# A change to a kernel

A Trainium2 kernel in raw Bass. Each change is traced through the code before it is run; then its result is given, and at the end why.

## The inputs

From the reference program:

~~~python
kernel_name = 'mk_adj_preln_d4_adj_128_d39bb3'
~~~

The reference program's inputs, by name, type and shape:

~~~text
x: float32 [8192, 128]
adj: float32 [8192, 8192]
L0_gnn_t: float32 [1]
L0_gnn_alpha: float32 [1]
L0_gnn_W: float32 [128, 128]
L0_gnn_b: float32 [128]
L1_gnn_W: float32 [128, 128]
L2_gnn_W: float32 [128, 128]
L2_gnn_b: float32 [128]
L3_gnn_W: float32 [128, 128]
L3_gnn_b: float32 [128]
~~~

## The kernel

This version passes the check below. Parts that the changes do not touch are left out, as marked.

~~~python
import concourse.bass as bass
from concourse import mybir
from contextlib import ExitStack
P = 128
TPG = 4
GROUP = TPG * P
PIECE = 512
SLOTS = 4
TOPK = 32
PREFIX = 64
NEAR = 4
HALFK = 16
ROUNDS_ALL = TOPK // 8
LIST = 1 + 2 * HALFK
# ... lines 15 to 19 left out
NAT = 4
CT = 4
SGG = 2
LN_EPS = 1e-5
# ... lines 24 to 29 left out
AX = mybir.AxisListType
RMAX = bass.bass_isa.ReduceOp.max
FAR_BELOW = -3.0e38
class Steps:
    def __init__(self, engine, semaphore, carrier):
        self.engine, self.semaphore, self.carrier = engine, semaphore, carrier
        self.base, self.turn, self.per, self.k = 0, None, 0, 0
    def value(self, k):
        return self.base + k if self.turn is None else self.turn * self.per + (self.base + k)
    def mark(self, instruction):
        instruction.then_inc(self.semaphore, 1)
        self.k += 1
        return self.k
    def settle(self, k=None, tell=None):
        self.engine.wait_ge(self.semaphore, self.value(self.k if k is None else k))
        if tell is not None:
            self.engine.sem_inc(tell, 1)
        elif self.turn is not None:
            self.engine.sem_inc(self.carrier, 1)
    def link(self, instruction, tell=None):
        self.mark(instruction)
        self.settle(tell=tell)
    def enter(self, turn, per):
        self.base, self.turn, self.per, self.k = self.base + self.k, turn, per, 0
    def leave(self, turns):
        assert self.k == self.per, (self.k, self.per)
        self.base, self.turn, self.k = self.base + turns * self.per, None, 0
def build(nc, x, adj, alpha, w0, b0, w1, w2, b2, w3, b3, out):
    N = x.shape[0]
    NT = N // P
    NG = NT // TPG
    NPC = N // PIECE
    BPP = PIECE // P
    NP = NT // 2
    K4 = NPC // SLOTS
    NSG = NG // SGG
    TSG = TPG * SGG
    SGW = GROUP * SGG
    CHUNKS = NT // CT
    ROW = P + 1
# ... lines 70 to 76 stand in the diff
    KROWS = 2
    NEAR_STEPS = (2, 5, 8, 11, 13, 15)
    GBS = 6
    assert NPC % SLOTS == 0 and CT == BPP and NSG == 8 and NEAR * PIECE == 2 * SGW and sum(NEAR_IN + NEAR_AFTER) == NT
    x_v = x.rearrange("(t p) f -> p t f", p=P)
    out_v = out.rearrange("(t p) f -> p t f", p=P)
    adj_v = adj.rearrange("(g r p) (c x) -> g c p r x", p=P, r=TPG, x=PIECE)
    adj_rows = adj.rearrange("(t p) n -> t p n", p=P)
    HEAD = PREFIX + 1
# ... lines 86 to 92 left out
    with ctx:
        def sb(name, shape, dt=fp32):
# ... lines 95 to 99 left out
        X = sb("X", [P, NT, P])
        HB = sb("HB", [P, NT, ROW])
        H = HB[:, :, 0:P]
        GR = sb("GR", [P, NT, ROW])
        G = GR[:, :, 0:P]
        AGG = H
        D = sb("D", [P, 9 * 1024])
        PIECES = sb("PIECES", [P, max(SLOTS * TPG * PIECE, N)])
        ATS = sb("ATS", [P, NAT, 2 * GROUP])
        AT = [ATS[:, i, :] for i in range(NAT)]
        HT = sb("HT", [P, 2, GROUP])
        agg4 = sb("agg4", [P, TPG, P])
        wnat = agg4[:, 0:2, :]
        iota = sb("iota", [P, PIECE])
        e4 = sb("e4", [P, 2, TPG])
        junk_rows = sb("junk_rows", [P, P])
        ident = sb("ident", [P, P])
        W = [sb(f"W{i}", [P, P]) for i in range(4)]
        bias = sb("bias", [P, 3, P])
        alph = sb("alph", [P, 2])
        IDX = sb("IDX", [P, NT, LIST], u16)
        idx_now = [sb(f"idx_now{i}", [P, 1 + HALFK], u32) for i in range(2)]
        OWNM = sb("OWNM", [P, NT])
        own4 = sb("own4", [P, TPG])
        RS = sb("RS", [P, NT])
        DEN = sb("DEN", [P, NT])
        FLAGS = sb("FLAGS", [P, 3, NT])
        CTL = sb("CTL", [1, 4, NT], i32)
        sm = sb("sm", [P, 14, NT])
# ... lines 129 to 132 left out
        s4 = sb("s4", [P, 10, TPG])
# ... lines 134 to 136 left out
        nothing = sb("nothing", [P, 1 + HALFK])
# ... lines 138 to 141 left out
        eps_col = sb("eps_col", [P, 1])
        pieces = [PIECES[:, i * TPG * PIECE:(i + 1) * TPG * PIECE].rearrange("p (r x) -> p r x", r=TPG)
# ... lines 144 to 162 left out
        CW = NPC * 8
        at = [0]
        def part(n):
            at[0] += n
# ... lines 167 to 173 stand in the diff
        zcum = part(TPG * PREFIX).rearrange("p (r k) -> p r k", r=TPG)
        ones = part(PREFIX)
        top = part(TPG * TOPK).rearrange("p (r k) -> p r k", r=TPG)
        topm = part(TPG * TOPK).rearrange("p (r k) -> p r k", r=TPG)
        topd = part(TPG * TOPK).rearrange("p (r k) -> p r k", r=TPG)
        KEY = [part(TPG * PIECE).rearrange("p (r x) -> p r x", r=TPG) for _ in range(NKEY)]
        psT = [pb(f"psT{i}", [P, 2 * GROUP]) for i in range(2)]
        psU = pb("psU", [P, 2 * GROUP])
        psA, psN = psU[:, 0:GROUP], psU[:, GROUP:2 * GROUP]
# ... lines 183 to 188 stand in the diff
            return (psA, psN)[h][:, 0:2 * ROW].rearrange("p (r f) -> p r f", f=ROW)
        junk_tile = junk_rows[:, :]
        banks = [[psT[i][:, 0:GROUP], psT[i][:, GROUP:2 * GROUP], (psA, psN)[i]] for i in range(2)]
        def acc(i, r):
# ... lines 193 to 208 left out
        pick_step = sem("pick_step")
        act_step = sem("act_step")
        piece_loaded = [sem(f"piece_loaded{i}") for i in range(SLOTS)]
# ... lines 212 to 229 left out
        from_act = sem("from_act")
# ... lines 231 to 244 left out
        pj_taken = sem("pj_taken")
# ... lines 246 to 276 left out
        HALF = [slice(0, NT // 2), slice(NT // 2, NT)]
        UNITS = NG
        STORED = 16 * (PAIRS // NAT)
        def pause(count):
            for _ in range(count):
                yield
# ... lines 283 to 288 stand in the diff
            return 16 * (NG * K4 + q // SLOTS + 1)
        @block.sync
        def _(sp):
            sp.dma_start(X[:, :, :], x_v).then_inc(s_load, 16)
            sp.dma_start(wnat[:, 0, :], w0).then_inc(s_load, 16)
            sp.dma_start(wnat[:, 1, :], w2).then_inc(s_load, 16)
            sp.dma_start(W[1][:, :], w1).then_inc(s_load, 16)
            sp.dma_start(W[3][:, :], w3).then_inc(s_load, 16)
            for n, b in enumerate((b0, b2, b3)):
                sp.dma_start(bias[:, n, :], b.partition_broadcast(P)).then_inc(s_load, 16)
            sp.dma_start(alph[:, 0:1], alpha.partition_broadcast(P)).then_inc(s_load, 16)
# ... lines 300 to 306 left out
                        sp.sem_inc(carrier["sp"], 1)
# ... lines 308 to 312 left out
            def store_pairs(n):
                for K in (2 * n, 2 * n + 1):
                    sp.wait_ge(pair_copied, K + 1)
                    sp.dma_start(turned[K // NP, K % NP, :, :], AT[K % NAT]).then_inc(pair_stored[K % NAT], 16)
            for n in range(NPIECES):
                if n >= SLOTS:
                    store_pairs(n - SLOTS)
                    sp.wait_ge(pair_transposed, 2 * (n - SLOTS + 1))
                    sp.wait_ge(masked, 2 * (n - SLOTS + 1))
                    if (n - SLOTS) % NPC == 0:
                        sp.wait_ge(scanned, 2 * (n - SLOTS) + 1)
                sp.dma_start(pieces[n % SLOTS], adj_v[n // NPC, n % NPC, :, :, :]).then_inc(piece_loaded[n % SLOTS], 16)
# ... lines 325 to 335 left out
                        sp.sem_inc(carrier["sp"], 1)
                        sp.dma_start(ring[0][:, 0, :], base_v[bass.ds(t, 1), :, :]).then_inc(extra_loaded, 16)
                        sp.wait_ge(extra_reduced, t + 1)
                        sp.sem_inc(carrier["sp"], 1)
                        sp.dma_start(base_v[bass.ds(t, 1), :, :], GB[:, 0, :]).then_inc(extra_stored, 16)
                        sp.wait_ge(extra_stored, t * 16 + 16)
                        sp.sem_inc(carrier["sp"], 1)
# ... lines 343 to 359 left out
            for k in range(2):
                sp.wait_ge(x_done, k + 1)
                sp.dma_start(out_v[:, HALF[k], :], X[:, HALF[k], :]).then_inc(s_out, 16)
            sp.wait_ge(s_out, 32)
        @block.gpsimd
        def _(pool):
            pool.memset(ident[:, :], 0.0).then_inc(s_ident, 1)
            pool.wait_ge(s_ident, 1)
            pool.affine_select(out=ident[:, :], in_=ident[:, :], compare_op=ALU.not_equal, fill=1.0,
                               base=0, pattern=[[-1, P]], channel_multiplier=1).then_inc(ident_ready, 1)
            pool.iota(own4[:, :], [[P, TPG]], base=1, channel_multiplier=1,
                      allow_small_or_imprecise_dtypes=True).then_inc(ident_ready, 1)
            pool.iota(iota[:, :], [[1, PIECE]], base=1, channel_multiplier=0,
                      allow_small_or_imprecise_dtypes=True).then_inc(ident_ready, 1)
            pool.memset(nothing[:, :], float(PREFIX)).then_inc(extra_constants, 1)
            pool.memset(IDXG[:, :, :], PREFIX).then_inc(extra_constants, 1)
            pool.wait_ge(extra_constants, 2)
# ... lines 377 to 383 stand in the diff
                    key = KEY[n % NKEY][:, r, :]
                    if r % KROWS == 0:
                        pool.wait_ge(masked, 2 * n + r // KROWS + 1)
                    pool.tensor_tensor(key, key, iota[:, :], ALU.mult).then_inc(keyed, 1)
            pool.wait_ge(flags_ready, 1)
            pool.partition_all_reduce(FLAGR[:, :, :].rearrange("p a t -> p (a t)"),
                                      FLAGS[:, :, :].rearrange("p a t -> p (a t)"), P, RMAX)\
# ... lines 391 to 440 left out
        def _(pe):
# ... lines 442 to 444 left out
            nc.tensor.transpose(psX[:, P:2 * P], wnat[:, 1, :], ident[:, :]).then_inc(weights_transposed, 1)
            def project(n, w):
                with pe.Fori(0, NG // 2) as i:
                    for h in range(2):
                        pe.wait_ge(staged, i * 2 + (n * NG + h + 1))
                        for r in range(TPG):
                            last = nc.tensor.transpose(psT[h][:, r * P:(r + 1) * P],
                                                       AT[h][:, r * P:(r + 1) * P], ident[:, :])
                        last.then_inc(stage_read, 1)
                    for h, ps in enumerate((psX, psY)):
                        pe.wait_ge(hT_copied, i * 2 + (n * NG + h + 1))
                        pe.wait_ge(proj_out, i * 2 + (n * NG + h + 1))
                        for r in range(TPG):
                            last = nc.tensor.matmul(ps[:, r * P:(r + 1) * P],
                                                    AT[h][:, GROUP + r * P:GROUP + (r + 1) * P], W[w][:, :],
                                                    start=True, stop=True)
                        last.then_inc(projected, 1)
            def turn_pair(K):
                n, h = K // 2, K % 2
                if h == 0:
                    pe.wait_ge(piece_loaded[n % SLOTS], 16 * (n // SLOTS + 1))
                if K >= 2:
                    pe.wait_ge(pair_copied, K - 1)
                for b in range(2):
                    x0 = h * 2 * P + b * P
                    for r in range(TPG):
                        last = nc.tensor.transpose(psT[h][:, b * GROUP + r * P:b * GROUP + (r + 1) * P],
                                                   pieces[n % SLOTS][:, r, x0:x0 + P], ident[:, :])
                last.then_inc(pair_transposed, 1)
            def add_pair(K):
                g, k = K // NP, K % NP
                pe.wait_ge(pair_copied, K + 1)
                if g and k == 0:
                    pe.wait_ge(agg_copied, g)
                for b in range(2):
                    j = 2 * k + b
                    for r in range(TPG):
                        last = nc.tensor.matmul(sum4(r), AT[K % NAT][:, b * GROUP + r * P:b * GROUP + (r + 1) * P],
                                                HB[:, j, :], start=(j == 0 and r % 2 == 0),
                                                stop=(j == NT - 1 and r % 2 == 1))
# ... lines 485 to 501 stand in the diff
                turn_pair(0)
                pe.wait_ge(pass_ready, 1)
                for K in range(PAIRS):
                    if K + 1 < PAIRS:
                        turn_pair(K + 1)
                    add_pair(K)
# ... lines 508 to 517 stand in the diff
                for r in range(TPG):
                    last = nc.tensor.transpose(psX[:, r * P:(r + 1) * P], AGG[:, u * TPG + r, :], ident[:, :])
                last.then_inc(pj_turned, 1)
            def project_h2(u):
                pe.wait_ge(pj_copied, UNITS + u + 1)
                pe.wait_ge(pj_taken, UNITS + u)
                if u == SGG:
                    pe.wait_ge(prefix_ready, 1)
                for r in range(TPG):
                    last = nc.tensor.matmul(psY[:, r * P:(r + 1) * P], HT[:, u % 2, r * P:(r + 1) * P], W[2][:, :],
                                            start=True, stop=True)
                last.then_inc(pj_out, 1)
            def turn_prefix():
                pe.wait_ge(pj_taken, UNITS + 1)
# ... lines 532 to 534 left out
            def turn_prefix_back():
                pe.wait_ge(pj_taken, UNITS + SGG)
                pe.wait_ge(prefix_scanned, 1)
                nc.tensor.transpose(psY[0:PREFIX, P:2 * P], pfx[:, 1, :], ident[:, :]).then_inc(prefix_n, 1)
            def turned_pass():
                pe.wait_ge(pair_copied, PAIRS)
                pe.wait_ge(agg_copied, NG)
                for s in range(NSG):
                    for k in range(NP):
                        q = s * NP + k
                        pe.wait_ge(piece_loaded[q % SLOTS], loaded(q))
# ... lines 546 to 551 left out
                        for b in range(2):
                            j = 2 * k + b
                            for r in range(TSG):
                                last = nc.tensor.matmul(acc(s % 2, r), wide[q % SLOTS][:, b, r * P:(r + 1) * P],
                                                        GR[:, j, :], start=(j == 0 and opens(r)),
                                                        stop=(j == NT - 1 and closes(r)))
                        last.then_inc(piece_multiplied, 1)
                        if s == 0:
                            first, end = PREPS[-1]
                            for u in range(first, end):
# ... lines 562 to 568 stand in the diff
                                if k == k0 + 2 * (u % 2):
                                    turn_h2(u)
                                if k == k0 + 1 + 2 * (u % 2):
                                    project_h2(u)
# ... lines 573 to 579 left out
            def chunk_products():
                for c in range(CHUNKS):
                    pe.wait_ge(tiles_made, (c + 1) * CT)
                    for s in range(NSG):
# ... lines 584 to 586 left out
                        for kk in range(2):
                            q = PIECES_L1 + 2 * m + kk
                            pe.wait_ge(piece_loaded[q % SLOTS], loaded(q))
                            for b in range(2):
# ... lines 591 to 595 left out
                                for r in range(TSG):
                                    last = nc.tensor.matmul(acc(m % 2, r), wide[q % SLOTS][:, b, r * P:(r + 1) * P],
                                                            Hc[c % 2][:, jj, :], start=(jj == 0 and opens(r)),
                                                            stop=(jj == CT - 1 and closes(r)))
                            last.then_inc(piece_multiplied, 1)
            def project_out():
                for u in range(NG):
                    pe.wait_ge(out_scaled, u // (NG // 2) + 1)
# ... lines 604 to 624 left out
        def _(act):
# ... lines 626 to 630 left out
            def job(out, in_, func, **kw):
                wait_job()
                nc.scalar.activation(out, in_, func, **kw).then_inc(from_act, 1)
            def project(n):
                with act.Fori(0, NG // 2) as i:
                    for h in range(2):
                        act.wait_ge(stage_read, i * 2 + (n * NG + h + 1 + 2))
                        act.wait_ge(projected, i * 2 + (n * NG + h + 1))
# ... lines 639 to 641 left out
            def copy_pair(K):
                act.wait_ge(pair_transposed, K + 1)
                if K >= NAT:
                    act.wait_ge(pair_used, K - NAT + 1)
                    act.wait_ge(pair_stored[K % NAT], 16 * (K // NAT))
                nc.scalar.activation(AT[K % NAT], psT[K % 2][:, :], ACT.Copy).then_inc(pair_copied, 1)
            def mask(K):
                n, rows = K // 2, slice(K % 2 * KROWS, (K % 2 + 1) * KROWS)
                act.wait_ge(piece_loaded[n % SLOTS], 16 * (n // SLOTS + 1))
                if n >= NKEY:
                    act.wait_ge(scanned, K - 2 * NKEY + 1)
                nc.scalar.activation(KEY[n % NKEY][:, rows, :], pieces[n % SLOTS][:, rows, :], ACT.Sign)\
                    .then_inc(masked, 1)
            def copy_sums(g):
# ... lines 656 to 658 left out
                for h in range(2):
                    t = g * TPG + 2 * h
                    nc.scalar.activation(RS[:, t:t + 2], sum4_rows(h)[:, :, P], ACT.Copy)
                    last = nc.scalar.activation(agg4[:, 2 * h:2 * h + 2, :], sum4_rows(h)[:, :, 0:P], ACT.Copy,
# ... lines 663 to 670 stand in the diff
                yield from pause(10)
                wait_job()
                for t in tiles:
# ... lines 674 to 683 stand in the diff
                    if t % TPG == TPG - 1:
                        u = t // TPG
                        act.wait_ge(pj_turned, u + 1)
# ... lines 687 to 692 stand in the diff
                wait_job()
                for t in tiles:
# ... lines 695 to 704 stand in the diff
            def adjacency_pass():
                prep = iter(())
                for K in range(PAIRS):
                    g, k = K // NP, K % NP
                    copy_pair(K)
                    mask(K)
                    if g and k == 0:
                        copy_sums(g - 1)
                        for first, end in PREPS:
                            if end == g:
# ... lines 715 to 727 left out
            def take_sums(s):
                act.wait_ge(piece_multiplied, SLOTS + (s + 1) * NP)
                for r in range(TSG):
                    t = s * TSG + r
                    st.mark(nc.scalar.activation(junk_tile, acc(s % 2, r)[:, 0:P], ACT.Square,
                                                 accum_out=sm[:, 2, t:t + 1]))
                    st.settle()
                for n, (first, end) in enumerate(SPANS):
                    ts = slice(s * TSG + first, s * TSG + end)
                    nc.scalar.activation(DEN[:, ts], acc_rows(s % 2, n)[:, :, P], ACT.Copy)
                    last = nc.scalar.activation(AGG[:, ts, :], acc_rows(s % 2, n)[:, :, 0:P], ACT.Copy)
                last.then_inc(sg_copied, 1)
            def l1_rows(s):
                first, end = s, s + 1
# ... lines 742 to 873 left out
        def _(dve):
# ... lines 875 to 878 left out
            def S(k, ts=slice(0, NT)):
                return sm[:, k, ts]
            def tell_act(n=1):
                asked[0] += n
                dve.sem_inc(for_act, n)
            def answered():
                dve.wait_ge(from_act, asked[0])
# ... lines 886 to 888 left out
            def by_row(a, n=NT):
                return a.unsqueeze(2).to_broadcast([P, n, P])
# ... lines 891 to 910 left out
            def artanh_asks(y, ts=slice(0, NT)):
                a, q = S(12, ts), S(11, ts)
                link(v.tensor_scalar(q, y, -1.0, 1.0, ALU.mult, ALU.add))
                link(v.reciprocal(q, q))
                link(v.scalar_tensor_tensor(a, y, 1.0, q, ALU.add, ALU.mult))
                tell_act()
            def artanh_ends(out, y, ts=slice(0, NT)):
                q, y2, m = S(11, ts), S(10, ts), S(9, ts)
                link(v.tensor_tensor(y2, y, y, ALU.mult))
                link(v.tensor_scalar(q, y2, 1.0 / 13, None, ALU.mult))
                for k in (11, 9, 7, 5, 3):
                    link(v.scalar_tensor_tensor(q, q, 1.0 / k, y2, ALU.add, ALU.mult))
                link(v.scalar_tensor_tensor(q, q, 1.0, y, ALU.add, ALU.mult))
                link(v.tensor_scalar(m, y, 0.25, None, ALU.is_lt))
                answered()
                link(v.scalar_tensor_tensor(q, S(13, ts), -0.5, q, ALU.mult, ALU.add))
                link(v.tensor_tensor(q, q, m, ALU.mult))
                link(v.scalar_tensor_tensor(out, S(13, ts), 0.5, q, ALU.mult, ALU.add))
# ... lines 929 to 931 left out
            def project(n, src, dest):
                def stage(i, h):
                    dve.wait_ge(stage_read, i * 2 + (n * NG + h + 1))
                    dve.sem_inc(carrier["dve"], 1)
                    v.tensor_copy(AT[h][:, 0:GROUP], tiles_of(src, i * 2 + h)).then_inc(staged, 1)
                def take(i, h, g):
                    dve.wait_ge(projected, i * 2 + (n * NG + h + 1 + 2))
                    dve.sem_inc(carrier["dve"], 1)
                    ps = (psX, psY)[h][:, :].rearrange("p (r f) -> p r f", f=P)
                    v.tensor_copy(g, ps).then_inc(proj_out, 1)
                for h in range(2):
                    stage(0, h)
                with dve.Fori(0, NG // 2 - 1) as i:
                    for h in range(2):
                        stage(i + 1, h)
                    for h in range(2):
                        take(i, h, tiles_of(dest, i * 2 + h))
# ... lines 949 to 978 stand in the diff
                pk.settle()
                yield
# ... lines 981 to 991 stand in the diff
                        for r in range(TPG):
                            pk.mark(v.max(top[:, r, to + rd * 8:to + rd * 8 + 8], keys[:, r, part_of]))
                        pk.settle()
                        yield
                        if rd + 1 < HALFK // 8:
                            for r in range(TPG):
                                pk.mark(v.match_replace(keys[:, r, part_of], top[:, r, to + rd * 8:to + rd * 8 + 8],
# ... lines 999 to 1050 stand in the diff
                     tell=x_updated)
# ... lines 1052 to 1112 stand in the diff
                for n in range(NPIECES):
                    g, c = n // NPC, n % NPC
                    if c == 0:
                        if g:
                            for _ in picks:
# ... lines 1118 to 1120 left out
                            for first, end in PREPS:
                                if end == g:
                                    for _ in prep:
                                        pass
# ... lines 1125 to 1131 stand in the diff
                        for r in range(h * KROWS, (h + 1) * KROWS):
                            last = v.max(cand[g % 2][:, r, c, :], KEY[n % NKEY][:, r, :])
                        last.then_inc(scanned, 1)
                    for _ in range(2):
# ... lines 1136 to 1150 left out
            def general_form():
                STEPS = 3 * ROUNDS_ALL + 5
                any_general = dve.value_load(CTL[0:1, 3, 0:1], min_val=0, max_val=1)
                with dve.If(any_general > 0):
                    ge = Steps(dve, general_step, carrier["dve"])
                    with dve.Fori(0, NT) as t:
# ... lines 1157 to 1159 left out
                        with dve.If(general > 0):
                            ge.enter(t, STEPS)
                            row = D[:, 0:N]
# ... lines 1163 to 1235 left out
            def l1_rows(s):
# ... lines 1237 to 1239 left out
                def T(k):
                    return S(k, ts)
# ... lines 1242 to 1311 left out
                for u in range(2 * first, 2 * end):
                    dve.wait_ge(pj_out, UNITS + u + 1)
                    v.tensor_tensor(AGG[:, u * TPG:(u + 1) * TPG, :], psY[:, :].rearrange("p (r f) -> p r f", f=P),
                                    group_bias(1), ALU.add).then_inc(pj_taken, 1)
                if first == 0:
                    dve.wait_ge(prefix_copied, 1)
                    link(v.tensor_tensor_scan(pfx[:, 1, :], pfx[:, 0, :], pfx[:, 0, :], FAR_BELOW, ALU.max, ALU.max),
                         tell=prefix_scanned)
# ... lines 1320 to 1331 left out
            def add_sums(c, s):
                m = c * NSG + s
                dve.wait_ge(piece_multiplied, SLOTS + PIECES_L1 + 2 * (m + 1))
                if c:
                    dve.wait_ge(sums_added, m - NSG + 1)
                for n, (first, end) in enumerate(SPANS):
                    sums = GR[:, s * TSG + first:s * TSG + end, :]
                    if c == 0:
                        last = v.tensor_copy(sums, acc_rows(m % 2, n))
                    else:
                        last = v.tensor_tensor(sums, acc_rows(m % 2, n), sums, ALU.add)
                last.then_inc(sums_added, 1)
            pk = Steps(dve, pick_step, carrier["dve"])
            dve.sem_inc(row_used, 1)
            link(v.memset(eps_col[:, :], LN_EPS))
            link(v.memset(HB[:, :, P], 1.0))
            dve.wait_ge(s_load, LOADS)
            dve.wait_ge(ident_ready, 3)
            dve.wait_ge(extra_constants, 3)
            link(v.tensor_scalar(alph[:, 1:2], alph[:, 0:1], -1.0, 1.0, ALU.mult, ALU.add))
            layernorm()
# ... lines 1353 to 1358 stand in the diff
            link(v.tensor_scalar(ctlf[:, 2, :], FLAGR[0:1, 2, :], 0.0, None, ALU.is_gt))
            link(v.tensor_scalar(ctlf[:, 3, :], ctlf[:, 2, :], float(HALFK), None, ALU.mult))
            for k in range(2):
                link(v.tensor_tensor(ctlf[:, k, :], FLAGR[0:1, k, :], ctlf[:, 3, :], ALU.max))
                link(v.tensor_scalar(CTL[:, k, :], ctlf[:, k, :], 1.0, float(HALFK), ALU.max, ALU.min))
            link(v.tensor_copy(CTL[:, 2, :], ctlf[:, 2, :]))
            link(v.tensor_reduce(CTL[:, 3, 0:1], ctlf[:, 2, :], AX.X, ALU.max), tell=ctl_ready)
# ... lines 1366 to 1442 left out
~~~

## The check

Each version is built for the chip and then run in the instruction-level simulator with its race detector on. The run must end, and the outputs must be finite and agree with the reference within bounds. A version can fail by a data race, a semaphore race, a deadlock, NaN or inf, wrong values, a read of memory that it has not written, or a refusal by the build. The simulator fills memory that was never written with NaN and refuses most reads of bytes that still belong to an earlier tile. The race detector takes semaphore waits and drains, with what follows from them, as order. Queue order serves between TensorE's matmuls and transposes, except in the row-tile case below; on another engine it does not order a compute instruction's write after an earlier compute instruction's read, whatever the distance. It also counts as data races, when nothing orders them, two engines on one PSUM bank and 32-partition quadrant, reads included; two matmuls from different row tiles of one tiling mode into one bank and quadrant; and two Pool instructions in which different Q7 cores both read or both write the same 16 partitions, the cores being counted from each operand's start partition. A wait on an engine's compute instruction covers its earlier compute instructions. Most reads of SBUF or PSUM bytes last written under another tensor's name are refused, padding included.

## Change 1, to the kernel above

~~~diff
--- before.py
+++ after.py
@@ -70,7 +70,8 @@
     SPANS = [(0, 3), (3, 6), (6, 8)]
     NEAR_IN = [0, 0, 6, 6, 6, 6, 6, 2]
     NEAR_AFTER = [0, 4, 6, 6, 6, 6, 4, 0]
-    PREPS = [(0, 4), (4, 7), (7, 10), (10, 13), (13, 16)]
+    PREPS = [(0, 3), (3, 6), (6, 9), (9, 12), (12, 16)]
+    UNIT_GAP = 12
     PAIRS = NG * NP
     NPIECES = NG * NPC
     NKEY = 3
@@ -167,7 +168,7 @@
             assert at[0] <= D.shape[1]
             return D[:, at[0] - n:at[0]]
         cand = [part(TPG * CW).rearrange("p (r c e) -> p r c e", r=TPG, e=8) for _ in range(2)]
-        cbase = part(NPC)
+        cbase = part(TPG * NPC)
         pos = part(TPG * CW).rearrange("p (r c e) -> p r c e", r=TPG, e=8)
         keys = part(TPG * CW).rearrange("p (r k) -> p r k", r=TPG)
         zero = part(TPG * PREFIX).rearrange("p (r k) -> p r k", r=TPG)
@@ -183,6 +184,16 @@
         psX = pb("psX", [P, GROUP])
         psY = pb("psY", [P, GROUP])
         halves = [psN, psA]
+        scratch = [0]
+        def narrow(n):
+            scratch[0] += n
+            assert scratch[0] <= psY.shape[1]
+            return psY[:, scratch[0] - n:scratch[0]]
+        s4p = narrow(10 * TPG).rearrange("p (k r) -> p k r", r=TPG)
+        e4p = narrow(2 * TPG).rearrange("p (k r) -> p k r", r=TPG)
+        basep = narrow(TPG * NPC)
+        ownp = narrow(TPG)
+        smp = narrow(14 * 12).rearrange("p (k t) -> p k t", t=12)
         def sum4(r):
             return (psA, psN)[r // 2][:, (r % 2) * ROW:(r % 2 + 1) * ROW]
         def sum4_rows(h):
@@ -283,6 +294,8 @@
         FULL_A = 16 * (1 + HALFK)
         FULL_B = 16 * HALFK
         PIECES_L1 = NSG * NP
+        def prep_rows(first, end):
+            return sm[:, :, 0:(end - first) * TPG] if end == NG else smp[:, :, 0:(end - first) * TPG]
         def tiles_of(A, g):
             return A[:, bass.ds(g * TPG, TPG)]
         def loaded(q):
@@ -377,7 +390,7 @@
             pool.memset(pfxn[PREFIX:HEAD, :], FAR_BELOW).then_inc(extra_constants, 1)
             pool.wait_ge(pass_ready, 1)
             pool.memset(ones, 1.0).then_inc(pick_constants, 1)
-            pool.iota(cbase, [[PIECE, NPC]], base=0, channel_multiplier=0,
+            pool.iota(cbase, [[0, TPG], [PIECE, NPC]], base=0, channel_multiplier=0,
                       allow_small_or_imprecise_dtypes=True).then_inc(pick_constants, 1)
             for n in range(NPIECES):
                 for r in range(TPG):
@@ -485,17 +498,19 @@
                 last.then_inc(pair_used, 1)
             def turn_h1(u, b):
                 pe.wait_ge(h1_ready, b + 1)
-                if u:
+                if u and b < len(PREPS) - 1:
+                    pe.wait_ge(pj_taken, u)
+                elif u:
                     pe.wait_ge(pj_copied, u)
                 for r in range(TPG):
                     last = nc.tensor.transpose(psX[:, r * P:(r + 1) * P], G[:, u * TPG + r, :], ident[:, :])
                 last.then_inc(pj_turned, 1)
-            def project_h1(u):
+            def project_h1(u, b):
                 pe.wait_ge(pj_copied, u + 1)
                 if u:
                     pe.wait_ge(pj_taken, u)
                 for r in range(TPG):
-                    last = nc.tensor.matmul(psY[:, r * P:(r + 1) * P], HT[:, u % 2, r * P:(r + 1) * P], W[1][:, :],
+                    last = nc.tensor.matmul((psX if b < len(PREPS) - 1 else psY)[:, r * P:(r + 1) * P], HT[:, u % 2, r * P:(r + 1) * P], W[1][:, :],
                                             start=True, stop=True)
                 last.then_inc(pj_out, 1)
             def adjacency_pass():
@@ -508,10 +523,10 @@
                     for b, (first, end) in enumerate(PREPS[:-1]):
                         turned_from = end * NP + 20 + 2 * (end - first)
                         for u in range(first, end):
-                            if K == turned_from + 4 * (u - first):
+                            if K == turned_from + UNIT_GAP * (u - first):
                                 turn_h1(u, b)
-                            if K == turned_from + 4 * (u - first) + 6:
-                                project_h1(u)
+                            if K == turned_from + UNIT_GAP * (u - first) + 5:
+                                project_h1(u, b)
             def turn_h2(u):
                 pe.wait_ge(h2_ready, u + 1)
                 pe.wait_ge(pj_copied, UNITS + u)
@@ -562,7 +577,7 @@
                                 if k == 9 + 2 * (u - first):
                                     turn_h1(u, len(PREPS) - 1)
                                 if k == 10 + 2 * (u - first):
-                                    project_h1(u)
+                                    project_h1(u, len(PREPS) - 1)
                         if s:
                             k0 = 20 if s <= 2 else 24
                             for u in range(2 * (s - 1), 2 * s):
@@ -663,8 +678,8 @@
                                                 scale=alph[:, 0:1])
                 last.then_inc(agg_copied, 1)
             def prepare(first, end):
+                tiles = range(first * TPG, end * TPG)
                 ts = slice(first * TPG, end * TPG)
-                tiles = range(first * TPG, end * TPG)
                 def square(row, t):
                     st.mark(nc.scalar.activation(junk_tile, G[:, t, :], ACT.Square, accum_out=sm[:, row, t:t + 1]))
                     st.settle()
@@ -674,10 +689,10 @@
                     square(0, t)
                     if t % 2:
                         yield
-                st.settle(tell=from_act)
-                yield from pause(5)
-                job(sm[:, 1, ts], sm[:, 0, ts], ACT.Sqrt)
-                yield from pause(5)
+                st.settle()
+                nc.scalar.activation(sm[:, 1, ts], sm[:, 0, ts], ACT.Sqrt, scale=1.0 / P, bias=eps_col[:, :])\
+                    .then_inc(from_act, 1)
+                yield from pause(9)
                 wait_job()
                 for t in tiles:
                     square(2, t)
@@ -687,6 +702,8 @@
                         if u >= 2:
                             act.wait_ge(pj_out, u - 1)
                         nc.scalar.activation(HT[:, u % 2, :], psX[:, :], ACT.Copy).then_inc(pj_copied, 1)
+                        if end < NG:
+                            yield from pause(UNIT_GAP - TPG)
                     yield
                 st.settle(tell=from_act)
                 yield from pause(8)
@@ -695,10 +712,9 @@
                     square(3, t)
                     if t % 2:
                         yield
-                st.settle(tell=from_act)
-                yield from pause(6)
-                job(sm[:, 2:4, ts], sm[:, 2:4, ts], ACT.Sqrt)
-                yield from pause(6)
+                st.settle()
+                nc.scalar.activation(sm[:, 7:9, ts], sm[:, 2:4, ts], ACT.Sqrt).then_inc(from_act, 1)
+                yield from pause(7)
                 job(sm[:, 13, ts], sm[:, 12, ts], ACT.Ln)
                 yield from pause(8)
                 job(sm[:, 5, ts], sm[:, 5, ts], ACT.Tanh)
@@ -949,30 +965,34 @@
                 for h in range(2):
                     take(NG // 2 - 1, h, dest[:, (NG - 2 + h) * TPG:(NG - 1 + h) * TPG, :])
                 dve.wait_ge(proj_out, (n + 1) * NG + 2)
+            def small_of(g):
+                return s4p if g < NG - 1 else s4
             def pick(g):
                 found = cand[g % 2]
+                sp = small_of(g)
                 cf, pf = [a.rearrange("p r c e -> p (r c e)") for a in (found, pos)]
-                base = cbase.unsqueeze(2).to_broadcast([P, NPC, 8])
+                base = basep if g < NG - 1 else cbase
                 kf = keys.rearrange("p r k -> p (r k)")
                 posk = pos.rearrange("p r c e -> p r (c e)")
                 near, far = slice(0, NEAR * 8), slice(NEAR * 8, CW)
                 lists = ((near, 0), (far, HALFK))
                 for r in range(TPG):
                     pk.mark(v.tensor_tensor_scan(zcum[:, r, :], ones, zero[:, r, :], 0.0, ALU.mult, ALU.add))
-                pk.mark(v.tensor_scalar(s4[:, 5, :], s4[:, 6, :], 0.0, None, ALU.is_lt))
+                pk.mark(v.tensor_scalar(sp[:, 5, :], sp[:, 6, :], 0.0, None, ALU.is_lt))
                 pk.settle()
                 yield
-                for r in range(TPG):
-                    pk.mark(v.tensor_tensor(keys[:, r, :].rearrange("p (c e) -> p c e", e=8), found[:, r, :, :], base,
-                                            ALU.add))
+                pk.mark(v.tensor_tensor(kf.rearrange("p (k e) -> p k e", e=8), cf.rearrange("p (k e) -> p k e", e=8),
+                                        base.unsqueeze(2).to_broadcast([P, TPG * NPC, 8]), ALU.add))
+                pk.mark(v.tensor_scalar(own4[:, :], ownp if g < NG - 1 else own4[:, :],
+                                        float(g * GROUP) if g < NG - 1 else float(GROUP), None, ALU.add))
                 pk.mark(v.tensor_scalar(pf, cf, 0.0, None, ALU.is_gt))
                 pk.settle()
                 yield
-                pk.mark(v.tensor_reduce(s4[:, 0, :], found[:, :, :, 7], AX.X, ALU.max))
+                pk.mark(v.tensor_reduce(sp[:, 0, :], found[:, :, :, 7], AX.X, ALU.max))
                 pk.mark(v.tensor_tensor(kf, kf, pf, ALU.mult))
                 pk.settle()
                 yield
-                pk.mark(v.tensor_reduce(s4[:, 1, :], posk, AX.X, ALU.add))
+                pk.mark(v.tensor_reduce(sp[:, 1, :], posk, AX.X, ALU.add))
                 for r in range(2):
                     pk.mark(v.scalar_tensor_tensor(keys[:, r, :], keys[:, r, :], own4[:, r:r + 1], keys[:, r, :],
                                                    ALU.not_equal, ALU.mult))
@@ -981,11 +1001,10 @@
                 for r in range(2, TPG):
                     pk.mark(v.scalar_tensor_tensor(keys[:, r, :], keys[:, r, :], own4[:, r:r + 1], keys[:, r, :],
                                                    ALU.not_equal, ALU.mult))
-                pk.mark(v.tensor_scalar(s4[:, 2, :], s4[:, 1, :], -1.0, float(TOPK), ALU.mult, ALU.add))
+                pk.mark(v.tensor_scalar(sp[:, 2, :], sp[:, 1, :], -1.0, float(TOPK), ALU.mult, ALU.add))
                 pk.settle()
                 yield
                 pk.mark(v.tensor_scalar(pf, kf, 0.0, None, ALU.is_gt))
-                pk.mark(v.tensor_scalar(own4[:, :], own4[:, :], float(GROUP), None, ALU.add))
                 pk.settle()
                 for rd in range(HALFK // 8):
                     for part_of, to in lists:
@@ -999,52 +1018,52 @@
                                                         keys[:, r, part_of], 0.0))
                             pk.settle()
                             yield
-                pk.mark(v.tensor_reduce(s4[:, 7, :], posk[:, :, near], AX.X, ALU.add))
-                pk.mark(v.tensor_reduce(s4[:, 8, :], posk[:, :, far], AX.X, ALU.add))
+                pk.mark(v.tensor_reduce(tiles_of(FLAGS[:, 0, :], g), posk[:, :, near], AX.X, ALU.add))
+                pk.mark(v.tensor_reduce(sp[:, 8, :], posk[:, :, far], AX.X, ALU.add))
                 pk.settle()
                 yield
-                pk.mark(v.tensor_tensor(zcum, zcum, s4[:, 2, :].unsqueeze(2).to_broadcast([P, TPG, PREFIX]), ALU.is_lt))
+                pk.mark(v.tensor_tensor(zcum, zcum, sp[:, 2, :].unsqueeze(2).to_broadcast([P, TPG, PREFIX]), ALU.is_lt))
                 pk.mark(v.tensor_scalar(topm, top, 0.0, None, ALU.is_gt))
-                pk.mark(v.tensor_scalar(s4[:, 4, :], s4[:, 0, :], 0.0, None, ALU.is_gt))
+                pk.mark(v.tensor_scalar(s4[:, 4, :], sp[:, 0, :], 0.0, None, ALU.is_gt))
                 pk.settle()
                 yield
-                pk.mark(v.tensor_reduce(s4[:, 3, :], zcum, AX.X, ALU.add))
-                pk.mark(v.scalar_tensor_tensor(s4[:, 4, :], s4[:, 1, :], float(TOPK) - 0.5, s4[:, 4, :], ALU.is_gt, ALU.max))
-                pk.mark(v.tensor_tensor(s4[:, 9, :], s4[:, 7, :], s4[:, 8, :], ALU.max))
+                pk.mark(v.tensor_reduce(sp[:, 3, :], zcum, AX.X, ALU.add))
+                pk.mark(v.scalar_tensor_tensor(s4[:, 4, :], sp[:, 1, :], float(TOPK) - 0.5, s4[:, 4, :], ALU.is_gt, ALU.max))
+                pk.mark(v.tensor_tensor(s4[:, 9, :], tiles_of(FLAGS[:, 0, :], g), sp[:, 8, :], ALU.max))
                 pk.settle()
                 yield
-                pk.mark(v.scalar_tensor_tensor(s4[:, 5, :], s4[:, 9, :], HALFK + 0.5, s4[:, 5, :], ALU.is_gt, ALU.max))
-                pk.mark(v.tensor_copy(tiles_of(FLAGS[:, 0, :], g), s4[:, 7, :]))
-                pk.mark(v.tensor_copy(tiles_of(FLAGS[:, 1, :], g), s4[:, 8, :]))
+                pk.mark(v.scalar_tensor_tensor(sp[:, 5, :], s4[:, 9, :], HALFK + 0.5, sp[:, 5, :], ALU.is_gt, ALU.max))
+                pk.mark(v.tensor_copy(tiles_of(FLAGS[:, 1, :], g), sp[:, 8, :]))
                 pk.settle()
                 yield
-                pk.mark(v.tensor_tensor(tiles_of(FLAGS[:, 2, :], g), s4[:, 4, :], s4[:, 5, :], ALU.max))
-                pk.mark(v.tensor_tensor(s4[:, 7, :], s4[:, 1, :], s4[:, 7, :], ALU.subtract))
-                slot0 = s4[:, 3, :].unsqueeze(2).to_broadcast([P, TPG, TOPK])
+                pk.mark(v.tensor_tensor(tiles_of(FLAGS[:, 2, :], g), s4[:, 4, :], sp[:, 5, :], ALU.max))
+                pk.mark(v.tensor_tensor(s4[:, 7, :], sp[:, 1, :], tiles_of(FLAGS[:, 0, :], g), ALU.subtract))
+                slot0 = sp[:, 3, :].unsqueeze(2).to_broadcast([P, TPG, TOPK])
                 pk.mark(v.scalar_tensor_tensor(topd, top, float(PREFIX), slot0, ALU.add, ALU.subtract))
                 pk.settle()
                 yield
-                pk.mark(v.tensor_tensor(s4[:, 7, :], s4[:, 7, :], s4[:, 8, :], ALU.subtract))
+                pk.mark(v.tensor_tensor(sp[:, 7, :], s4[:, 7, :], sp[:, 8, :], ALU.subtract))
                 pk.mark(v.tensor_tensor(topd, topd, topm, ALU.mult))
                 pk.settle()
                 yield
-                pk.mark(v.tensor_scalar(tiles_of(OWNM, g), s4[:, 7, :], -1.0, -FAR_BELOW, ALU.add, ALU.mult))
+                pk.mark(v.tensor_scalar(tiles_of(OWNM, g), sp[:, 7, :], -1.0, -FAR_BELOW, ALU.add, ALU.mult))
                 pk.mark(v.tensor_tensor(tiles_of(IDX[:, :, 1:LIST], g), topd, slot0, ALU.add))
-                pk.mark(v.tensor_copy(tiles_of(IDX[:, :, 0], g), s4[:, 3, :]))
+                pk.mark(v.tensor_copy(tiles_of(IDX[:, :, 0], g), sp[:, 3, :]))
                 pk.settle()
             def update(g):
                 ts = slice(g * TPG, (g + 1) * TPG)
                 yield from pause(2)
                 dve.wait_ge(agg_copied, g + 1)
-                link(v.tensor_scalar(e4[:, 0, :], RS[:, ts], alph[:, 0:1], alph[:, 1:2], ALU.mult, ALU.add))
-                link(v.tensor_scalar(e4[:, 1, :], e4[:, 0, :], 0.0, None, ALU.is_equal))
-                link(v.tensor_tensor(e4[:, 0, :], e4[:, 0, :], e4[:, 1, :], ALU.add))
-                link(v.reciprocal(e4[:, 0, :], e4[:, 0, :]))
-                link(v.tensor_scalar(e4[:, 1, :], e4[:, 1, :], -1.0, 1.0, ALU.mult, ALU.add))
-                link(v.tensor_tensor(e4[:, 0, :], e4[:, 0, :], e4[:, 1, :], ALU.mult))
+                link(v.tensor_scalar(e4p[:, 0, :], RS[:, ts], alph[:, 0:1], alph[:, 1:2], ALU.mult, ALU.add))
+                mark(v.tensor_scalar(e4[:, 0, :], e4p[:, 0, :], 0.0, None, ALU.is_equal))
+                mark(v.tensor_scalar(e4[:, 1, :], e4p[:, 0, :], 0.0, None, ALU.not_equal))
+                settle()
+                link(v.tensor_tensor(e4p[:, 0, :], e4p[:, 0, :], e4[:, 0, :], ALU.add))
+                link(v.reciprocal(e4p[:, 0, :], e4p[:, 0, :]))
+                link(v.tensor_tensor(e4p[:, 0, :], e4p[:, 0, :], e4[:, 1, :], ALU.mult))
                 link(v.scalar_tensor_tensor(agg4[:, :, :], H[:, ts, :], alph[:, 1:2], agg4[:, :, :], ALU.mult, ALU.add))
                 yield
-                link(v.tensor_tensor(agg4[:, :, :], agg4[:, :, :], by_row(e4[:, 0, :], TPG), ALU.mult))
+                link(v.tensor_tensor(agg4[:, :, :], agg4[:, :, :], by_row(e4p[:, 0, :], TPG), ALU.mult))
                 link(v.tensor_tensor(agg4[:, :, :], agg4[:, :, :], group_bias(0), ALU.add))
                 yield
                 link(v.scalar_tensor_tensor(X[:, ts, :], agg4[:, :, :], 0.0, X[:, ts, :], ALU.max, ALU.add),
@@ -1052,61 +1071,72 @@
             def prepare(first, end):
                 ts = slice(first * TPG, end * TPG)
                 n = (end - first) * TPG
+                rows = prep_rows(first, end)
                 def T(k):
-                    return S(k, ts)
+                    return rows[:, k, :]
+                def U(k):
+                    return sm[:, k, ts]
                 yield from pause(5)
                 link(v.tensor_reduce(T(0), X[:, ts, :], AX.X, ALU.add))
                 yield
                 link(v.tensor_scalar(T(0), T(0), -1.0 / P, None, ALU.mult))
                 link(v.tensor_tensor(G[:, ts, :], X[:, ts, :], by_row(T(0), n), ALU.add))
                 tell_act()
-                yield from pause(n // 2 + 5)
+                yield from pause(n // 2 + 7)
                 answered()
-                link(v.tensor_scalar(T(0), T(0), 1.0 / P, LN_EPS, ALU.mult, ALU.add))
-                tell_act()
-                yield from pause(5)
-                answered()
-                link(v.reciprocal(T(1), T(1)))
+                link(v.reciprocal(T(1), U(1)))
                 link(v.scalar_tensor_tensor(G[:, ts, :], G[:, ts, :], 0.0, by_row(T(1), n), ALU.max, ALU.mult),
                      tell=h1_ready)
                 tell_act()
-                yield from pause(8)
+                yield from pause(13)
+                ps = psY if end == NG else psX
                 for u in range(first, end):
                     dve.wait_ge(pj_out, u + 1)
-                    v.tensor_copy(G[:, u * TPG:(u + 1) * TPG, :], psY[:, :].rearrange("p (r f) -> p r f", f=P))\
+                    v.tensor_copy(G[:, u * TPG:(u + 1) * TPG, :], ps[:, :].rearrange("p (r f) -> p r f", f=P))\
                         .then_inc(pj_taken, 1)
-                    yield from pause(4)
+                    yield from pause(UNIT_GAP if u + 1 < end else 4)
                 answered()
                 dve.wait_ge(pj_taken, end)
                 tell_act()
-                yield from pause(n // 2 + 6)
+                yield from pause(n // 2 + 11)
                 answered()
-                link(v.tensor_scalar(T(4), T(3), 0.0, None, ALU.add))
-                link(v.tensor_scalar(sm[:, 2:4, ts], sm[:, 2:4, ts], 1e-30, None, ALU.max))
+                y, ys, q, y2, m = T(5), U(1), T(11), U(10), U(9)
+                link(v.tensor_scalar(rows[:, 2:4, :], sm[:, 7:9, ts], 1e-15, None, ALU.max))
+                mark(v.tensor_scalar(ys, T(2), 1.0 - 1e-5, None, ALU.min))
+                link(v.tensor_scalar(y, T(2), 1.0 - 1e-5, None, ALU.min))
+                link(v.tensor_scalar(U(0), y, -1.0, 1.0, ALU.mult, ALU.add))
+                link(v.reciprocal(U(0), U(0)))
+                link(v.scalar_tensor_tensor(U(12), y, 1.0, U(0), ALU.add, ALU.mult))
                 tell_act()
-                yield from pause(6)
+                yield from pause(7)
+                link(v.tensor_tensor(y2, y, ys, ALU.mult))
+                link(v.tensor_scalar(q, y2, 1.0 / 13, None, ALU.mult))
+                for k in (11, 9, 7, 5, 3):
+                    link(v.scalar_tensor_tensor(q, q, 1.0 / k, y2, ALU.add, ALU.mult))
+                link(v.scalar_tensor_tensor(q, q, 1.0, ys, ALU.add, ALU.mult))
+                link(v.tensor_scalar(m, y, 0.25, None, ALU.is_lt))
                 answered()
-                link(v.tensor_scalar(T(5), T(2), 1.0 - 1e-5, None, ALU.min))
-                artanh_asks(T(5), ts)
-                yield from pause(6)
-                artanh_ends(T(6), T(5), ts)
-                yield
-                link(v.reciprocal(T(7), T(2)))
-                link(v.tensor_tensor(T(5), T(3), T(7), ALU.mult))
-                link(v.tensor_tensor(T(5), T(5), T(6), ALU.mult))
+                link(v.scalar_tensor_tensor(q, U(13), -0.5, q, ALU.mult, ALU.add))
+                link(v.tensor_tensor(q, q, m, ALU.mult))
+                link(v.scalar_tensor_tensor(U(6), U(13), 0.5, q, ALU.mult, ALU.add))
+                yield
+                link(v.reciprocal(U(8), T(2)))
+                link(v.tensor_tensor(T(5), T(3), U(8), ALU.mult))
+                link(v.tensor_tensor(U(5), T(5), U(6), ALU.mult))
                 tell_act()
                 yield from pause(7)
                 answered()
-                link(v.reciprocal(T(7), T(3)))
-                link(v.tensor_tensor(T(7), T(7), T(5), ALU.mult))
-                link(v.tensor_tensor(T(6), T(7), T(7), ALU.mult))
-                link(v.tensor_tensor(T(6), T(6), T(4), ALU.mult))
+                link(v.reciprocal(T(8), T(3)))
+                link(v.tensor_tensor(T(7), T(8), U(5), ALU.mult))
+                link(v.tensor_scalar(U(8), T(7), 0.0, None, ALU.add))
+                link(v.tensor_tensor(T(6), T(7), U(8), ALU.mult))
+                link(v.tensor_tensor(T(6), T(6), U(3), ALU.mult))
                 link(v.tensor_scalar(T(6), T(6), -1.0, 1.0, ALU.mult, ALU.add))
                 link(v.tensor_scalar(T(6), T(6), 1e-5, None, ALU.max))
                 yield
                 link(v.reciprocal(T(6), T(6)))
                 link(v.tensor_scalar(GR[:, ts, P], T(6), 2.0, -1.0, ALU.mult, ALU.add))
-                link(v.scalar_tensor_tensor(T(7), T(6), 2.0, T(7), ALU.mult, ALU.mult))
+                link(v.scalar_tensor_tensor(T(7), T(6), 2.0, U(8), ALU.mult, ALU.mult))
                 link(v.tensor_tensor(G[:, ts, :], G[:, ts, :], by_row(T(7), n), ALU.mult), tell=g_ready)
             def adjacency_pass():
                 picks, sums, prep = iter(()), iter(()), iter(())
@@ -1125,7 +1155,7 @@
                                     prep = prepare(first, end)
                         dve.wait_ge(piece_loaded[n % SLOTS], 16 * (n // SLOTS + 1))
                         pk.mark(v.tensor_scalar(zero, pieces[n % SLOTS][:, :, 0:PREFIX], 0.0, None, ALU.is_equal))
-                        pk.mark(v.tensor_reduce(s4[:, 6, :], pieces[n % SLOTS][:, :, 0:PREFIX], AX.X, ALU.min))
+                        pk.mark(v.tensor_reduce(small_of(g)[:, 6, :], pieces[n % SLOTS][:, :, 0:PREFIX], AX.X, ALU.min))
                         pk.settle()
                     for h in range(2):
                         dve.wait_ge(keyed, n * TPG + (h + 1) * KROWS)
@@ -1353,6 +1383,8 @@
             project(0, H, H)
             dve.sem_inc(pass_ready, 1)
             dve.wait_ge(pick_constants, 2)
+            link(v.tensor_copy(basep, cbase))
+            link(v.tensor_copy(ownp, own4[:, :]))
             adjacency_pass()
             dve.sem_inc(flags_ready, 1)
             dve.wait_ge(flags_reduced, 1)
~~~

### Trace

1. The hunks in order.
 - PREPS becomes (0,3),(3,6),(6,9),(9,12),(12,16), and UNIT_GAP=12 is new.
 - `cbase` grows to TPG*NPC columns of D.
 - `psY` is carved into `s4p`, `e4p`, `basep`, `ownp`, `smp`.
 - `prep_rows` is added, and the `cbase` iota gets two dimensions.
 - `project_h1` uses psX for all but the last block, with a new wait in `turn_h1` and new K positions.
 - ACT `prepare`: fused Sqrt with `eps_col`, second Sqrt into sm rows 7:9, new pauses.
 - DVE `pick`, `update` and `prepare` move small rows to PSUM. `FLAGS[:,0]` is written directly and `own4` is computed earlier.
 - `basep` and `ownp` are copied before the pass.

2. Sizes. NSG=8 gives NG=16, NT=64, N=8192, NPC=16, NP=32, PAIRS=512. D in columns: cand 1024, cbase 64, pos 512, keys 512, zero 256, zcum 256, ones 64, the three top arrays 384, KEY 6144. The sum is 9216, and D has 9*1024 = 9216. The assertion is `<=`, so it holds exactly. psY: 40+8+64+4+168 = 284 of 512. `smp` has 12 columns, and blocks 0 to 3 need exactly 12.

3. Is each VectorE operand legal? The Trainium skill's PSUM page says that a second PSUM tensor input reads as zeros. In `pick`, the pairs are cf+basep, zcum/sp2, sp1/s4[4], FLAGS/sp8, s4[9]/sp5, s4[4]/sp5, sp1/FLAGS, top/slot0, s4[7]/sp8 and topd/slot0: one PSUM input each. In `update`: e4p with e4, and agg4 with e4p. In `prepare`: X/T0, G/T1, T5/U0, T5/U1, q/U10, q/U1, U13/q, q/U9, T3/U8, T5/U6, T8/U5, T7/U8, T6/U3, T6/U8 and G/T7. Each has at most one. All PSUM writes are fp32, and Pool and DMA touch none of it.

4. Who writes the new rows first? `basep` and `ownp` are copied after `pick_constants` 2 and `ident_ready` 3, and after DVE has waited for `proj_out`, so project(0) has left psY. `s4p[6]` is written by the reduce at c==0 before `pick` reads it, and `s4[6]` for g=15 likewise. Rows T(0), T(1), T(2:4), T(5), T(11), T(6), T(7), T(8) are each written before they are read.

5. Does PE write psY while DVE still uses the scratch? Blocks 0 to 3 project into psX. The first psY matmul is `project_h1(12, 4)`, behind `pj_copied` 13, behind `pj_turned` 13, behind `h1_ready` 5. DVE signals that in prepare(12,16), after update(15), whose X it consumes. The drain of picks that places pick(14) before pick(15) is at the end of the pass, in lines that are left out. With that drain, no scratch access remains beside the matmul.

6. psX now has two roles. Unit u: PE transposes, ACT copies (`pj_copied` u+1), PE multiplies, DVE copies (`pj_taken`). The next transpose in blocks 0 to 3 waits `pj_taken, u`. For u=12 it waits only `pj_copied` 12. Could DVE still be reading unit 11? DVE waited `pj_taken, end` with end=12 before finishing that prepare, and `h1_ready` 5 comes later. Ordered. Units 13 to 15 multiply into psY, so `pj_copied` suffices there.

7. Last block: `prep_rows` returns sm columns 0:16, while U takes 48:64. They do not overlap. ACT's accumulators and Sqrt outputs fall in 48:64. take_sums(0) writes sm[:,2,0:8] only after PE finishes s=0, which multiplies GR tiles 48..63. Those need `g_ready`; that wait is in left-out lines. Tile 48 is k=24 and the projections end at k=16, so a wait there leaves room.

8. Handshake count. DVE tells five times per prepare and waits five times. ACT answers with Sqrt, settle after row 2, Sqrt, Ln, Tanh: five, against five wait_job calls. Both direct Sqrts follow `st.settle()`, so their inputs have landed.

9. Can the new spacing deadlock? Block (0,3), steps relative to K=96. DVE: answered at 5+1+13=19. ACT: Sqrt at 10+6=16, second wait_job at 25, first `pj_turned` wait at 28. PE: turns at 26, 38, 50 and projections at 31, 43, 55. ACT copies at 28, 40, 52 (8+1+3=12 between them). DVE takes at 32, 44, 56. Turn 1 at 38 needs the take at 32; that DVE step has scanned through relative K=33, which ACT can mask before the turn at 38. Each wait points to an earlier position.

10. The tail: DVE reaches `answered` at 60, while ACT tells at 52+8+1=61. Is this a cycle? ACT's mask at 61 needs `scanned` only five or so halves back, and DVE has scanned through 61 before its step at 60. PE does not wait on DVE there. It closes. Then ACT's second Sqrt comes at 61+8+6=75 against DVE's 60+17=77; Ln 82 against 84; Tanh 90 against 92. All lie before 96. Block (9,12) turns at K=410, 422, 434 and projects last at 439, below 512.

11. Values in `pick`. `own4` formerly grew after use; now own4 = ownp + 512g for g up to 14, and for g=15 own4 (14*512)+512. Equal. kf index r*128+c*8+e splits into k=r*16+c, and the iota [[0,4],[512,16]] gives 512c. Both have 64 elements. `FLAGS[:,0]` stands in for s4[7] and is settled before each read. Within each mark group no output feeds another instruction.

12. Values in `prepare`: sqrt(sum/P+eps) is as before. max(sqrt(x),1e-15) equals sqrt(max(x,1e-30)). U(3) keeps the raw square since Sqrt now writes rows 7:9, replacing the old T(4). U(8) is overwritten only after DVE has read it. `update` yields the same reciprocal with zero rows cleared.

13. Buffer reuse: DVE overwrites G of unit u after `pj_out`, behind `pj_copied`, which follows ACT's squares of that unit. HT[u%2] is rewritten after `pj_out, u-1`. `eps_col` is set and settled long before. The definitions of bare `mark` and `settle` in the DVE block are left out.

14. The riskiest new access is the psY scratch against the last block's matmul, closed by `h1_ready` b+1 through `pj_copied`. Next is psX reuse, closed by `pe.wait_ge(pj_taken, u)`. No fault was found; the forecast is a pass, with residual risk in unprinted helper lines and the exactly full D.

Verdict before the run: it passes the check (chance of passing: 85 in 100).

### Result

The version passed the check. It also gave the right result on a Trainium2 chip.

## Why change 1 passed

A near version failed with a data race:

~~~text
PsumBankConflict: PSUM bank conflict (core 0): DVE WRITE(psY) and the earlier Activation WRITE(psY) both use PSUM bank 7, partitions 0-31, and nothing orders them: the earlier instruction is Activation instruction #256 and engine DVE is only synchronized with Activation instructions through #251.
Prior Instruction I-24969 : ACT Activation out=[dt.float32@junk_rows_set:[[128, 128], [1, 128]], dt.float32@psY_set+120:[[512, 128], [1, 1]]] in=[dt.float32@GR_set+516:[[8256, 128], [1, 128]], 0, 1, 0] func=ActivationFunctionType.Square  update:S[act_step]++1
[cut]
~~~

From that version to this one (the hunks that bear on the fault; 5 others are left out):

~~~diff
--- before.py
+++ after.py
@@ -680,8 +680,7 @@
             def prepare(first, end):
                 tiles = range(first * TPG, end * TPG)
-                rows = prep_rows(first, end)
+                ts = slice(first * TPG, end * TPG)
                 def square(row, t):
-                    k = t - first * TPG
-                    st.mark(nc.scalar.activation(junk_tile, G[:, t, :], ACT.Square, accum_out=rows[:, row, k:k + 1]))
+                    st.mark(nc.scalar.activation(junk_tile, G[:, t, :], ACT.Square, accum_out=sm[:, row, t:t + 1]))
                     st.settle()
                 yield from pause(10)
@@ -691,8 +690,8 @@
                     if t % 2:
                         yield
-                st.settle(tell=from_act)
-                yield from pause(5)
-                job(rows[:, 1, :], rows[:, 0, :], ACT.Sqrt)
-                yield from pause(5)
+                st.settle()
+                nc.scalar.activation(sm[:, 1, ts], sm[:, 0, ts], ACT.Sqrt, scale=1.0 / P, bias=eps_col[:, :])\
+                    .then_inc(from_act, 1)
+                yield from pause(9)
                 wait_job()
                 for t in tiles:
@@ -714,11 +713,10 @@
                     if t % 2:
                         yield
-                st.settle(tell=from_act)
-                yield from pause(6)
-                job(rows[:, 2:4, :], rows[:, 2:4, :], ACT.Sqrt)
-                yield from pause(6)
-                job(sm[:, 13, first * TPG:end * TPG], rows[:, 12, :], ACT.Ln)
+                st.settle()
+                nc.scalar.activation(sm[:, 7:9, ts], sm[:, 2:4, ts], ACT.Sqrt).then_inc(from_act, 1)
+                yield from pause(7)
+                job(sm[:, 13, ts], sm[:, 12, ts], ACT.Ln)
                 yield from pause(8)
-                job(rows[:, 5, :], rows[:, 5, :], ACT.Tanh)
+                job(sm[:, 5, ts], sm[:, 5, ts], ACT.Tanh)
             def adjacency_pass():
                 prep = iter(())
~~~

psY became VectorE scratch: `s4p`, `e4p`, `basep`, `ownp` and `smp` share bank 7 with the projection output. `pick` and `update` write it throughout the adjacency pass, interleaved with `prepare`. The easiest break is therefore a second engine in that bank.

In this version ScalarE never names `smp`. In `prepare` its squares use `accum_out=sm[:, row, t:t + 1]`, and its Sqrt, Ln and Tanh all work in `sm`. VectorE moves values between `sm` and `smp` itself. TensorE writes psY in `project(0, H, H)`, before the scratch is filled, and next for the last block, behind `pe.wait_ge(h1_ready, b + 1)`, after the scratch is finished.

The near version had `accum_out=rows[:, row, k:k + 1]`. The message shows such a Square writing `psY_set+120`. `smp` starts at column 40+8+64+4 = 116, so that is row 0, column 4; the input `GR_set+516` is tile 4 (4 × 129), in block (0, 3). The DVE instruction is not named; it is likely one from `pick` or `update`, which do not wait for the running squares. DVE was synchronized only through Activation #251, not #256.

The deciding rule is in the message and the Trainium skill's PSUM page: two engines on one bank and quadrant must be ordered, even at different columns. The handshake orders the rows of `prepare`, not all scratch in the bank.

The trace in hindsight. The forecast was right. Steps 5 and 6 decided most of it: they order TensorE against VectorE in psY and psX. Step 7 places ScalarE's accumulators in `sm`, but only for columns 48:64 of the last block. No step says that ScalarE stays out of psY in blocks 0 to 3, the pair on which the near version failed, so that risk was passed over. Step 5 partly rested on the left-out end of the pass, step 7 on the unseen `g_ready` wait and step 13 on the hidden `mark` and `settle`. The pass settles those doubts, and the spacing of steps 9 and 10, for the simulator; the chip run gave the right result.

To carry over. When small per-row values move into a shared PSUM bank, list every engine that touches any column of that bank, accumulator outputs included, and order each cross-engine pair by bank and quadrant rather than by the rows a handshake covers.
